# A change to a kernel

A Trainium2 kernel in raw Bass. Each change is traced through the code before it is run; then its result is given, and at the end why.

## The kernel

This version passes the check below. Parts that the changes do not touch are left out, as marked.

~~~python
from contextlib import ExitStack
import concourse.bass as bass
from concourse import mybir
P = 128
ALU = mybir.AluOpType
ACT = mybir.ActivationFunctionType
AX = mybir.AxisListType
F32 = mybir.dt.float32
F32R = mybir.dt.float32r
BF16 = mybir.dt.bfloat16
F16 = mybir.dt.float16
I32 = mybir.dt.int32
U32 = mybir.dt.uint32
MAGIC = 12582912.0
F16_BASE = 1536.0
F16_BITS = 26112.0
def moe_ffn(nc, x, xT, packed, w, b3, fwT, fbias, out, NB, G):
    T, H = x.shape
    E = b3.shape[0]
    C = T // P
    HK = H // P
    MK = (packed.shape[1] - NB - HK - HK * E - 3 * E) // (2 * E)
    M = MK * P
    WE = HK * M + MK * M + MK * H
    W2O, W3O = HK * M, HK * M + MK * M
    TW = 2 * P
    FULL = 2 * T // TW
    NT = FULL + 2 * (E - 2)
    NU = 2 * NT
    DUMMY = 2 * T
    CW = C * E
    SB = T // NB
    assert C * 2 == NB and SB * 2 == P and HK == 2 and MK == 4
    with ExitStack() as ctx:
        def sb(name, shape, dt=F32):
            return ctx.enter_context(nc.sbuf_tensor(name, shape, dt))
        def sem(name):
            return ctx.enter_context(nc.semaphore(name))
        pair_rows = nc.dram_tensor("pair_rows", [2 * T + 2 * P, H], F32, kind="Internal").ap()
        CH = 1024
        EC = WE // CH
        SLOT = 2 * WE
        FILL = 2 * EC
        W3_PIECES = MK * H // CH
# ... lines 45 to 48 left out
        stage = sb("stage", [P, 2 * WE])
        slots = [nc.alloc_sbuf_tensor_at(f"slot{n}", [P, SLOT], F32, offset=ring_at + n * SLOT * 4)
                 for n in range(2)] + room
        def slot_words(n, words):
            return slots[n][:, 0:words]
        x_feat = slot_words(1, HK * T).rearrange("p (k t) -> p k t", k=HK)
        x_tok = slot_words(3, C * H)
        GC = 4
        TG = GC * P
        NX = T // TG
        EX = E + 1
        DEEP = 4
# ... lines 61 to 63 left out
        HC = C // 2
        HALF = (P + NU) * HC // 2
# ... lines 66 to 73 left out
        CG = 4
        NG = C // CG
# ... lines 76 to 78 left out
        def tmp(words):
            taken[0] += words
            assert taken[0] <= scratch.shape[1]
            return scratch[:, taken[0] - words:taken[0]]
# ... lines 83 to 86 left out
        h1T = [sb(f"h1T_{n}", [P, MK * TW], F32R) for n in ("rounded", "rest")]
        h2T = [sb(f"h2T_{n}", [P, MK * TW], F32R) for n in ("rounded", "rest")]
# ... lines 89 to 95 left out
        def unpack(words, parts=P):
            at[0] += words
            return packed_sb[0:parts, at[0] - words:at[0]]
# ... lines 99 to 103 left out
        b1_col, b2_col = unpack(E * MK), unpack(E * MK)
# ... lines 105 to 136 left out
        first = small[:, 18 * C:19 * C]
# ... lines 138 to 146 left out
        slot = small[:, 0 * C:2 * C].rearrange("p (k c) -> p k c", k=2)
# ... lines 148 to 154 left out
        pace_i = sb("pace_i", [P, NT + 1], I32)
        pace_w1 = sb("pace_w1", [P, NT], I32)
        pace_w2 = sb("pace_w2", [P, NT + 1], I32)
# ... lines 158 to 181 left out
        bank = [ctx.enter_context(nc.psum_tensor(f"bank{n}", [P, 512], F32)) for n in range(8)]
        p_l1, p_l2, p_l3, p_t0 = bank[0:2], bank[2:4], bank[4], bank[5]
        p_rank, p_total, p_table = bank[0], bank[1], bank[6:8]
        p_gate, p_small = bank[6], bank[7]
        p_gateT, p_batch, p_first = bank[0:4], bank[4], bank[4]
        p_qT = [bank[0], bank[1]]
        p_out = [[bank[2], bank[3]], [bank[4], bank[5]]]
        packed_in = sem("packed_in")
        ffn_in = sem("ffn_in")
        bias_in = sem("bias_in")
        feat_in = [sem(f"feat_in{n}") for n in range(NX)]
        tok_in = sem("tok_in")
        squares_done, squares_added = sem("squares_done"), sem("squares_added")
        sums_rounded, sums_ready = sem("sums_rounded"), sem("sums_ready")
        gateT_done, gateT_copied, gateT_turned = sem("gateT_done"), sem("gateT_copied"), sem("gateT_turned")
        first_ready, first_done = sem("first_ready"), sem("first_done")
        side_copied = sem("side_copied")
        expert_in = [sem(f"expert_in{n}") for n in range(2)]
        slots_ready = sem("slots_ready")
        in_tile_ready, tokens_ready = sem("in_tile_ready"), sem("tokens_ready")
        rows_ready, rows_high = sem("rows_ready"), sem("rows_high")
        distances = sem("distances")
        raw_ready = sem("raw_ready")
        chunks_rounded = sem("chunks_rounded")
        chunks_done = sem("chunks_done")
        pool_step = sem("pool_step")
        ident_ready, consts_ready = sem("ident_ready"), sem("consts_ready")
# ... lines 209 to 224 left out
        paced = sem("paced")
# ... lines 226 to 231 left out
        gathered = [sem(f"gathered{n}") for n in range(2)]
        scattered = [sem(f"scattered{n}") for n in range(2)]
        t0_done, xt_rounded, xt_ready = sem("t0_done"), sem("xt_rounded"), sem("xt_ready")
        l1_done, h1_biased, h1T_rounded, h1T_ready = (
            sem("l1_done"), sem("h1_biased"), sem("h1T_rounded"), sem("h1T_ready"))
        l2_done, h2_biased, h2T_rounded, h2T_ready = (
            sem("l2_done"), sem("h2_biased"), sem("h2T_rounded"), sem("h2T_ready"))
# ... lines 239 to 249 left out
        PEEL = 2
        def turns(eng, body):
            for i in range(PEEL):
                body(0, i)
            with eng.Fori(0, (FULL - PEEL) // 2) as pair:
                body(2 * pair, PEEL)
                body(2 * pair, PEEL + 1)
            more = eng.value_load(extra[0:1, 0:1], min_val=0, max_val=NT - FULL)
            with eng.Fori(0, (NT - FULL) // 2) as pair:
                with eng.If(2 * pair < more):
                    body(2 * pair, FULL)
                with eng.If(2 * pair + 1 < more):
                    body(2 * pair, FULL + 1)
            body(more, FULL, True)
        def later(tile, n, first):
            return not isinstance(tile, int) or n >= first
        def raw_chunk(piece):
            at = piece % (2 * FILL) // FILL * WE + piece % EC * CH
            return stage[:, bass.ds(at, CH)]
        def group_of(ap, g):
            return ap[:, g * CG * H:(g + 1) * CG * H]
        block = ctx.enter_context(nc.Block())
        QC = C // 4
        def half(ap, n):
            return ap[:, n // 2, n % 2 * HC:(n % 2 + 1) * HC]
        def quarter(ap, n):
            return ap[:, n * QC * H:(n + 1) * QC * H].rearrange("p (c h) -> p c h", c=QC)
        def token_rows(dram, first_row, n):
            return dram[first_row + n * QC * P:first_row + (n + 1) * QC * P, :].rearrange("(c p) h -> p c h", p=P)
        @block.sync
        def _(sp):
            sp.dma_start(packed_sb[:, :], packed).then_inc(packed_in, 16)
            for g in range(NX):
                sp.dma_start(x_feat[:, :, g * TG:(g + 1) * TG],
                             xT[:, g * TG:(g + 1) * TG].rearrange("(k p) t -> p k t", p=P)).then_inc(feat_in[g], 16)
            def load_expert(e, slot):
                sp.dma_start(stage[:, slot * WE:(slot + 1) * WE], w[:, bass.ds(e * WE, WE)]).then_inc(expert_in[slot], 16)
            load_expert(0, 0)
            sp.wait_ge(expert_in[0], 16)
            sp.sem_inc(raw_ready, FILL)
            sp.wait_ge(gateT_turned, NX)
            sp.wait_ge(chunks_done, EC)
            sp.dma_start(ring[:, SLOT:2 * SLOT].bitcast(F32), ring[:, 0:SLOT].bitcast(F32)).then_inc(side_copied, 16)
            for g in range(NX):
                sp.dma_start(x_tok[:, g * GC * H:(g + 1) * GC * H].rearrange("p (c h) -> p c h", c=GC),
                             x[g * TG:(g + 1) * TG, :].rearrange("(c p) h -> p c h", p=P)).then_inc(tok_in, 16)
            sp.wait_ge(side_copied, 16)
            sp.sem_inc(chunks_rounded, EC)
            sp.sem_inc(chunks_done, EC)
            sp.wait_ge(put_ready, 1)
            for h in range(2):
                sp.wait_ge(gathered[h], 32)
            load_expert(1, 1)
            sp.wait_ge(expert_in[1], 16)
            sp.sem_inc(raw_ready, FILL)
            with sp.Fori(1, E // 2) as turn:
                for slot in range(2):
                    sp.wait_ge(chunks_done, turn * 2 * FILL + (slot - 1) * FILL)
                    load_expert(2 * turn + slot, slot)
                    sp.wait_ge(expert_in[slot], 16 * turn + 16)
                    sp.sem_inc(raw_ready, FILL)
            def wait_scatters(col):
                rows_done = sp.value_load(scatters[0:1, col:col + 1], min_val=16, max_val=16 * NT)
                sp.wait_ge(scattered[0], rows_done)
                sp.wait_ge(scattered[1], rows_done)
            wait_scatters(0)
            for n in range(4):
                sp.dma_start(quarter(y_low, n), token_rows(pair_rows, 0, n)).then_inc(low_in[n], 16)
                sp.wait_ge(low_in[n], 16)
            sp.wait_ge(chunks_done, FILL * E)
            for n in range(4):
                wait_scatters(2 + n if n < 3 else 1)
                sp.dma_start(quarter(y_high, n), token_rows(pair_rows, T, n)).then_inc(high_in[n], 16)
            out_v = out.rearrange("(g c p) h -> p g c h", p=P, c=CG)
# ... lines 324 to 329 left out
        def _(pool):
            steps = [0]
            def step(ins):
                steps[0] += 1
                ins.then_inc(pool_step, 1)
                pool.wait_ge(pool_step, steps[0])
            def one_on_diagonal(m):
                step(nc.gpsimd.affine_select(out=m[:, :], in_=m[:, :], compare_op=ALU.not_equal, fill=1.0, base=0,
                                             pattern=[[-1, P]], channel_multiplier=1))
# ... lines 339 to 352 left out
            def count(out_ap, pattern, base=0, mult=0):
                return nc.gpsimd.iota(out_ap, pattern=pattern, base=base, channel_multiplier=mult,
                                      allow_small_or_imprecise_dtypes=True)
# ... lines 356 to 365 left out
            def first_gather():
                pool.wait_ge(take_first, 1)
                for h in range(2):
                    nc.gpsimd.indirect_dma_start(
                        rows[h][:, :], None, x,
                        bass.IndirectOffsetOnAxis(ap=take_row[:, h:h + 1].bitcast(U32), axis=0)
                    ).then_inc(gathered[h], 16)
            first_gather()
            pool.wait_ge(tiles_counted, 1)
            quarters = incl[:, (E - 1) * C:E * C].rearrange("p (q c) -> p q c", c=QC)[:, 0:3, QC - 1]
            step(nc.gpsimd.tensor_scalar(scatters_f[:, 2:5], quarters, 1.0 / TW, 0.5 - 0.5 / TW, ALU.mult, ALU.add))
# ... lines 377 to 383 left out
            def gather(tile, n):
                i = tile + n
                pool.wait_ge(t0_done, i)
                for h in range(2):
                    nc.gpsimd.tensor_copy(take_now[h][:, :], take_row[:, bass.ds(2 * i + h, 1)]).then_inc(take_set, 1)
                for h in range(2):
                    pool.wait_ge(take_set, 2 * i)
                    pool.sem_inc(dma_go, 1)
                    nc.gpsimd.indirect_dma_start(
                        rows[h][:, :], None, x,
                        bass.IndirectOffsetOnAxis(ap=take_now[h][:, 0:1].bitcast(U32), axis=0)
                    ).then_inc(gathered[h], 16)
            def scatter(tile, n):
                i = tile + n
                if later(tile, n, 1):
                    for h in range(2):
                        pool.wait_ge(scattered[h], 16 * i)
                for h in range(2):
                    nc.gpsimd.tensor_copy(put_now[h][:, :], put_row[:, bass.ds(2 * i + h, 1)]).then_inc(put_set, 1)
                pool.wait_ge(y_ready, i + 1)
                for h in range(2):
                    pool.wait_ge(put_set, 2 * i + 2)
                    pool.sem_inc(dma_go, 1)
                    nc.gpsimd.indirect_dma_start(
                        pair_rows, bass.IndirectOffsetOnAxis(ap=put_now[h][:, 0:1].bitcast(U32), axis=0),
                        y[h][:, :], None).then_inc(scattered[h], 16)
            def add_bias(tile, n):
                part = x_res[:, bass.ds((tile + n) * H, H)]
                nc.gpsimd.tensor_tensor(part, part, fb_b[:, :], ALU.add).then_inc(res_biased, 1)
            gather(0, 1)
            def turn(tile, n, last=False):
                if isinstance(tile, int) and n == 0:
                    pool.wait_ge(take_ready, 1)
                    pool.wait_ge(ffn_in, 32)
                    pool.wait_ge(tok_in, 16 * NX)
                if not last:
                    gather(tile, n + 2)
                if n < FULL:
                    add_bias(tile, n)
                if isinstance(tile, int) and n == 1:
                    pool.wait_ge(put_ready, 1)
                if later(tile, n, 1):
                    scatter(tile, n - 1)
            turns(pool, turn)
            pool.wait_ge(low_scaled, 4)
            pool.wait_ge(high_scaled, 1)
            last = slice(3 * QC * H, C * H)
            nc.gpsimd.tensor_tensor(y_high[:, last], y_high[:, last], y_low[:, last], ALU.add).then_inc(high_summed, 1)
        @block.scalar
        def _(act):
            act.wait_ge(ident_ready, 1)
            nc.scalar.activation(root[:, 0:1], ident[:, 0:1], ACT.Sqrt)
            act.dma_start(fw_sb[:, :].rearrange("p (k o) -> p k o", k=HK),
                          fwT.rearrange("(k p) o -> p k o", p=P)).then_inc(ffn_in, 16)
            act.dma_start(fb_b[:, :], fbias.partition_broadcast(P)).then_inc(ffn_in, 16)
            def round_chunk(piece, side):
                nc.scalar.activation(ring[:, bass.ds(side * SLOT + piece % EC * (2 * CH), CH)],
                                     raw_chunk(piece), ACT.Copy).then_inc(chunks_rounded, 1)
            def square_group(g):
                act.wait_ge(feat_in[g], 16)
                if g >= DEEP:
                    act.wait_ge(squares_added, g - DEEP + 1)
                nc.scalar.activation(squares[g % DEEP], x_feat[:, :, g * TG:(g + 1) * TG], ACT.Square
                                     ).then_inc(squares_done, 1)
            def round_sums(g):
                act.wait_ge(squares_added, g + 1)
                if g >= DEEP:
                    act.wait_ge(gateT_done, g - DEEP + 1)
                nc.scalar.activation(sums_split[g % DEEP][0][:, :], square_sums[g % DEEP], ACT.Copy
                                     ).then_inc(sums_rounded, 1)
            def copy_gates(g):
                act.wait_ge(gateT_done, g + 1)
                if g >= DEEP:
                    act.wait_ge(gateT_turned, g - DEEP + 1)
                nc.scalar.activation(gateT[g % DEEP], p_gateT[g % DEEP][0:EX, :], ACT.Copy).then_inc(gateT_copied, 1)
            for g in range(NX + 2):
                if g < NX:
                    square_group(g)
                if 1 <= g <= NX:
                    round_sums(g - 1)
                if g >= 2:
                    copy_gates(g - 2)
                if 5 <= g < 5 + EC:
                    act.wait_ge(raw_ready, EC)
                    round_chunk(g - 5, 0)
            act.dma_start(b3_b[:, :], b3.rearrange("e m -> (e m)").partition_broadcast(P)).then_inc(bias_in, 16)
            act.wait_ge(mean_ready, 1)
            nc.scalar.activation(root[:, :], mean_sq[:, :], ACT.Sqrt).then_inc(root_ready, 1)
            act.wait_ge(slots_ready, 1)
            for n in range(2, 4):
                for c in range(HC):
                    last = nc.scalar.activation(onehot_r[n][:, c // 2, :, c % 2], each_r[:, :, 0], ACT.Square, scale=-1.0,
                                                bias=slot_high[:, (n - 2) * HC + c:(n - 2) * HC + c + 1])
                last.then_inc(distances, 1)
                act.wait_ge(distances, n - 1)
                nc.scalar.activation(onehot_r[n], onehot_r[n], ACT.Relu, scale=-1.0, bias=one_e[:, 0:1]
                                     ).then_inc(rows_high, 1)
            def expert(tile, n):
                if isinstance(tile, int) and n < 2:
                    return 0
                return act.value_load(tile_e[0:1, bass.ds(tile + n, 1)], min_val=0, max_val=E - 1)
            def hidden(tile, n, e, psum, bias, done, biased, dst, ready):
                i = tile + n
                for b in range(2):
                    act.wait_ge(done, 2 * i + b + 1)
                    for m in range(2):
                        part = psum[b][:, m * TW:(m + 1) * TW]
                        last = nc.scalar.activation(part, part, ACT.Relu, bias=bias[:, bass.ds(e * MK + (2 * b + m), 1)])
                    last.then_inc(biased, 1)
                    act.wait_ge(biased, 2 * i + b + 1)
                    nc.scalar.activation(dst[:, b * 2 * TW:(b + 1) * 2 * TW], psum[b][:, :], ACT.Copy).then_inc(ready, 1)
            def fill_some(tile, n):
                i = tile + n
                if isinstance(tile, int) and n == 0:
                    act.wait_ge(logits_ready, 1)
                    nc.scalar.activation(prob[:, :], prob[:, :], ACT.Exp).then_inc(exp_done, 1)
                    return
                done = act.value_load(pace_i[0:1, bass.ds(i, 1)], min_val=EC, max_val=FILL * E)
                goal = act.value_load(pace_i[0:1, bass.ds(i + 1, 1)], min_val=EC, max_val=FILL * E)
                w3_from = act.value_load(pace_w2[0:1, bass.ds(i + 1, 1)], min_val=EC - W3_PIECES,
                                         max_val=FILL * E - W3_PIECES)
                with act.If(done < goal):
                    with act.Fori(done, w3_from) as piece:
                        act.wait_ge(raw_ready, piece + 1)
                        round_chunk(piece, 1 - n % 2)
                    if later(tile, n, 1):
                        act.wait_ge(l3_done, i)
                    with act.Fori(w3_from, goal) as piece:
                        act.wait_ge(raw_ready, piece + 1)
                        round_chunk(piece, 1 - n % 2)
            def turn(tile, n, last=False):
                if isinstance(tile, int) and n == 1:
                    act.wait_ge(paced, 1)
                if not last:
                    e = expert(tile, n)
                    hidden(tile, n, e, p_l1, b1_col, l1_done, h1_biased, h1T[0], h1T_rounded)
                    fill_some(tile, n)
                    e = expert(tile, n)
                    hidden(tile, n, e, p_l2, b2_col, l2_done, h2_biased, h2T[0], h2T_rounded)
            turns(act, turn)
            for n in range(4):
                act.wait_ge(low_in[n], 16)
                for c in range(n * QC, (n + 1) * QC):
                    part = y_low[:, c * H:(c + 1) * H]
                    last = nc.scalar.activation(part, part, ACT.Copy, scale=pair_w[:, 0, c:c + 1])
                last.then_inc(low_scaled, 1)
            act.wait_ge(high_in[3], 16)
            for c in range(3 * QC, C):
# ... lines 532 to 541 left out
        def _(dve):
            steps = [0]
            V = nc.vector
            def step(ins):
                steps[0] += 1
                ins.then_inc(vec_step, 1)
                dve.wait_ge(vec_step, steps[0])
            def by_ce(ap):
                return ap.rearrange("p (c e) -> p c e", e=E)
            def over_e(ap):
                return ap.unsqueeze(2).to_broadcast([P, C, E])
            def split(piece, side):
                at = side * SLOT + piece % EC * (2 * CH)
                V.tensor_tensor(ring[:, bass.ds(at + CH, CH)], raw_chunk(piece), ring[:, bass.ds(at, CH)].bitcast(F32),
                                ALU.subtract).then_inc(chunks_done, 1)
            e_of = count_e[:, :].unsqueeze(1).to_broadcast([P, C, E])
            step(V.memset(f16_base[:, :], -F16_BASE))
# ... lines 559 to 575 left out
            def batch_gates():
                dve.wait_ge(cond_done, 1)
                dve.wait_ge(consts_ready, 1)
                step(V.tensor_tensor(gb[:, :], p_small[0:NB, 0:E], wgb_sb[:, :], ALU.add))
                step(V.tensor_tensor(gb[:, :], gb[:, :], ggb_sb[:, :], ALU.add))
                V.tensor_tensor(gb_col[:, :].rearrange("p (c e) -> p c e", e=E),
                                gb[:, :].unsqueeze(1).to_broadcast([NB, C, E]),
                                batch_col[:, :].unsqueeze(2).to_broadcast([NB, C, E]), ALU.mult).then_inc(gb_ready, 1)
                dve.wait_ge(ffn_in, 32)
                V.tensor_reduce(fsum[:, :], fw_sb[:, :], AX.X, ALU.add, apply_absolute_value=True
                                ).then_inc(fsum_ready, 1)
            def output_weights():
                dve.wait_ge(fsum_done, 1)
                step(V.tensor_scalar(w_scale[:, :], p_small[:, 16:17], 1.0 / (H * H), None, ALU.mult))
                step(V.tensor_scalar(thr[:, 0:1], w_scale[:, :], 0.5, None, ALU.mult))
                step(V.tensor_scalar(thr[:, 1:2], w_scale[:, :], -0.5, None, ALU.mult))
                step(V.tensor_scalar(fw_pos[:, :], fw_sb[:, :], thr[:, 0:1], None, ALU.is_gt))
                step(V.scalar_tensor_tensor(fw_pos[:, :], fw_sb[:, :], thr[:, 1:2], fw_pos[:, :],
                                            ALU.is_lt, ALU.subtract))
                step(V.tensor_scalar(fw_q[:, :, :].rearrange("p k o -> p (k o)"), fw_pos[:, :], -1.0, None,
                                     ALU.mult))
            def add_squares(g):
                dve.wait_ge(squares_done, g + 1)
                if g >= DEEP:
                    dve.wait_ge(sums_ready, g - DEEP + 1)
                V.tensor_tensor(square_sums[g % DEEP], squares[g % DEEP][:, 0, :], squares[g % DEEP][:, 1, :], ALU.add
                                ).then_inc(squares_added, 1)
            def rest_of_sums(g):
                dve.wait_ge(sums_rounded, g + 1)
                if g >= DEEP:
                    dve.wait_ge(gateT_done, g - DEEP + 1)
                rounded, rest = sums_split[g % DEEP]
                V.tensor_tensor(rest[:, :], square_sums[g % DEEP], rounded[:, :].bitcast(F32), ALU.subtract
                                ).then_inc(sums_ready, 1)
            for g in range(NX + 1):
# ... lines 611 to 618 left out
                elif g >= 6:
                    dve.wait_ge(chunks_rounded, g - 5)
                    split(g - 6, 0)
            dve.wait_ge(chunks_rounded, EC)
            split(EC - 1, 0)
            dve.wait_ge(gates_done, 1)
            dve.wait_ge(gateT_turned, NX)
            gates_of = p_gate[:, 0:C * EX].rearrange("p (c e) -> p c e", e=EX)
            V.tensor_scalar(mean_sq[:, :].unsqueeze(2), gates_of[:, :, E:EX], 1.0 / H, 1e-6, ALU.mult, ALU.add
# ... lines 628 to 636 left out
            def largest(values, peak, number, onehot):
                step(V.tensor_reduce(peak[:, :], by_ce(values[:, :]), AX.X, ALU.max))
                step(V.tensor_tensor(by_ce(t8[:, :]), by_ce(values[:, :]), over_e(peak[:, :]), ALU.is_equal))
                step(V.tensor_tensor(by_ce(t8[:, :]), by_ce(t8[:, :]), e_of, ALU.mult))
                step(V.tensor_reduce(number[:, :], by_ce(t8[:, :]), AX.X, ALU.min))
                step(V.tensor_tensor(by_ce(onehot[:, :]), e_of, over_e(number[:, :]), ALU.is_equal))
# ... lines 643 to 648 left out
            def pick(dst, onehot, values, product=t8):
                step(V.tensor_tensor(product[:, :], onehot[:, :], values[:, :], ALU.mult))
                step(V.tensor_reduce(dst, by_ce(product[:, :]), AX.X, ALU.add))
# ... lines 652 to 676 left out
            def pairs(ap, n):
                return ap.rearrange("p (c two) -> p c two", two=2).unsqueeze(2).to_broadcast([P, HC // 2, n, 2])
            def over_chunks(ap, n):
                return ap.unsqueeze(1).to_broadcast([P, HC // 2, n, 2])
            def tokens(n):
                return token_no[:, n % 2 * HC:(n % 2 + 1) * HC]
            def first_tiles_of(n):
                step(V.tensor_tensor(first_t[n], pairs(half(slot_t, n), 4), over_chunks(each_t[:, 0:4, :], 4), ALU.is_equal))
                V.tensor_tensor(first_t[n], first_t[n], pairs(tokens(n), 4), ALU.mult).then_inc(first_ready, 1)
            def tiles_of(n):
                V.tensor_tensor(onehot_t[n], pairs(half(slot_t, n), NU), over_chunks(each_t, NU),
                                ALU.is_equal).then_inc(in_tile_ready, 1)
                dve.wait_ge(in_tile_ready, n + 1)
                V.tensor_tensor(onehot_t[n], onehot_t[n], pairs(tokens(n), NU), ALU.mult).then_inc(tokens_ready, 1)
            def rows_of(n):
                V.tensor_tensor(onehot_r[n], pairs(half(slot_r, n), P), over_chunks(each_r, P),
                                ALU.is_equal).then_inc(rows_ready, 1)
# ... lines 694 to 697 left out
            def first_rows():
                dve.wait_ge(first_done, 1)
                step(V.tensor_copy(tab[:, 0:4], p_first[:, 0:4]))
                step(V.scalar_tensor_tensor(tab_x[:, 0:4], tab[:, 0:4], 0.0, tab[:, 0:4], ALU.is_le, ALU.add))
                V.tensor_scalar(take_row[:, 0:4], tab_x[:, 0:4], T / 2 - 1.0, None, ALU.add).then_inc(take_first, 1)
            first_rows()
            def pace_of_tiles():
                past_te = past[:, :].rearrange("p (t e) -> p t e", t=NT)
                ends = tile_end[:, 0:E - 1].unsqueeze(1).to_broadcast([P, NT, E - 1])
                step(V.tensor_tensor(past_te, count_t[:, 0:NT].unsqueeze(2).to_broadcast([P, NT, E - 1]), ends, ALU.is_ge))
                step(V.tensor_reduce(tile_x[:, :], past_te, AX.X, ALU.add))
                V.tensor_copy(tile_e[:, :], tile_x[:, :])
                step(V.tensor_tensor(pace[:, 1:NT], tile_x[:, 1:NT], tile_x[:, 0:NT - 1], ALU.add))
                for dst, pieces in ((pace_i, FILL), (pace_w2, FILL - W3_PIECES), (pace_w1, FILL - W2_PIECES - W3_PIECES)):
                    last = V.tensor_scalar(dst[:, 1:NT], pace[:, 1:NT], float(EC), float(pieces), ALU.mult, ALU.add)
                step(last)
                dve.sem_inc(paced, 1)
            def all_rows():
                dve.wait_ge(tables_done, 2)
                step(V.tensor_copy(tab[:, :], p_table[0][:, 0:NU]))
                step(V.tensor_tensor(tab[:, :], tab[:, :], p_table[1][:, 0:NU], ALU.add))
                step(V.scalar_tensor_tensor(tab_x[:, :], tab[:, :], 0.0, tab[:, :], ALU.is_le, ALU.add))
                V.tensor_scalar(take_row[:, 4:NU], tab_x[:, 4:NU], T / 2 - 1.0, None, ALU.add).then_inc(take_ready, 1)
            def results_rows():
                V.tensor_scalar(tab_k[:, :], p_table[1][:, 0:NU], 0.0, float(T), ALU.not_equal, ALU.mult)
                step(V.scalar_tensor_tensor(tab_v[:, :], tab[:, :], 0.0, dummy_no[:, :], ALU.is_equal, ALU.mult))
                step(V.tensor_tensor(tab_v[:, :], tab_v[:, :], tab_k[:, :], ALU.add))
                V.scalar_tensor_tensor(put_row[:, :], tab_x[:, :], T / 2 - 1.0, tab_v[:, :], ALU.add, ALU.add
                                       ).then_inc(put_ready, 1)
            def weights_of_pairs(part):
                if part == 0:
                    dve.wait_ge(exp_done, 1)
                    step(V.tensor_reduce(top[:, :], by_ce(prob[:, :]), AX.X, ALU.add))
                    step(V.reciprocal(top[:, :], top[:, :]))
                    step(V.tensor_tensor(by_ce(prob[:, :]), by_ce(prob[:, :]), over_e(top[:, :]), ALU.mult))
                elif part == 1:
                    pick(pair_w[:, 0, :], is_first, prob, is_first)
                elif part == 2:
                    pick(pair_w[:, 1, :], is_second, prob, is_second)
            dve.wait_ge(bias_in, 16)
            def rest_of_hidden(tile, n, psum, rounded, dst, ready):
                i = tile + n
                for b in range(2):
                    col = slice(b * 2 * TW, (b + 1) * 2 * TW)
                    dve.wait_ge(rounded, 2 * i + b + 1)
                    V.tensor_tensor(dst[1][:, col], psum[b][:, :], dst[0][:, col].bitcast(F32),
                                    ALU.subtract).then_inc(ready, 1)
            def split_some(tile, n):
                i = tile + n
                done = dve.value_load(pace_i[0:1, bass.ds(i, 1)], min_val=EC, max_val=FILL * E)
                goal = dve.value_load(pace_i[0:1, bass.ds(i + 1, 1)], min_val=EC, max_val=FILL * E)
                with dve.If(done < goal):
                    with dve.Fori(done, goal) as piece:
                        dve.wait_ge(chunks_rounded, piece + 1)
                        split(piece, 1 - n % 2)
            def features(tile, n):
                dve.wait_ge(t0_done, tile + n + 1)
                V.tensor_copy(xt[0][:, :], p_t0[:, :]).then_inc(xt_rounded, 1)
                dve.wait_ge(xt_rounded, tile + n + 1)
                V.tensor_tensor(xt[1][:, :], p_t0[:, :], xt[0][:, :].bitcast(F32), ALU.subtract).then_inc(xt_ready, 1)
            def results(tile, n):
                i = tile + n
                e = dve.value_load(tile_e[0:1, bass.ds(i, 1)], min_val=0, max_val=E - 1)
                dve.wait_ge(l3_done, i + 1)
                if later(tile, n, 1):
                    for h in range(2):
                        dve.wait_ge(scattered[h], 16 * i)
                V.tensor_tensor(y_both[:, :].rearrange("p (h o) -> p h o", h=2),
                                p_l3[:, :].rearrange("p (h o) -> p h o", h=2),
                                b3_b[:, bass.ds(e * H, H)].unsqueeze(1).to_broadcast([P, 2, H]),
                                ALU.add).then_inc(y_ready, 1)
            def turn(tile, n, last=False):
                if not last:
                    rest_of_hidden(tile, n, p_l1, h1T_rounded, h1T, h1T_ready)
                    features(tile, n + 1)
                if isinstance(tile, int) and n == 0:
                    all_rows()
                if later(tile, n, 1):
                    results(tile, n - 1)
                if not last:
                    if later(tile, n, 1):
                        split_some(tile, n)
                    rest_of_hidden(tile, n, p_l2, h2T_rounded, h2T, h2T_ready)
                if isinstance(tile, int) and n == 0:
                    results_rows()
                if isinstance(tile, int):
                    weights_of_pairs(2 * n)
                    weights_of_pairs(2 * n + 1)
            pace_of_tiles()
            V.tensor_tensor(by_ce(prob[:, :]), by_ce(prob[:, :]), over_e(top[:, :]), ALU.subtract
                            ).then_inc(logits_ready, 1)
            V.tensor_tensor(by_ce(is_first[:, :]), e_of, over_e(which[:, 0, :]), ALU.is_equal)
            step(V.tensor_tensor(by_ce(is_second[:, :]), e_of, over_e(which[:, 1, :]), ALU.is_equal))
# ... lines 791 to 794 left out
            dve.wait_ge(extra_ready, 1)
            turns(dve, turn)
            for n in range(4):
                part = slice(n * QC * H, (n + 1) * QC * H)
# ... lines 799 to 816 left out
            AHEAD = 4
            def round_group(g):
                part = group_of(y_high, g)
                V.tensor_scalar(part, part, i_inv[:, 0:1], MAGIC + F16_BITS, ALU.mult, ALU.add).then_inc(rounded, 1)
# ... lines 821 to 833 left out
        def _(pe):
            PE = nc.tensor
            def by_ec(ap):
                return ap[:, :].rearrange("p (c e) -> p e c", e=E)
            def keep_busy(n):
                for _ in range(n):
                    PE.matmul(p_t0[:, 0:P], ident[:, :], ident[:, :], start=True, stop=True)
# ... lines 841 to 845 left out
            def gates_by_expert(g):
                pe.wait_ge(feat_in[g], 16)
                if g >= DEEP:
                    pe.wait_ge(gateT_copied, g - DEEP + 1)
                for k in range(HK):
                    PE.matmul(p_gateT[g % DEEP][0:EX, :], wgf[:, k, 0:EX], x_feat[:, k, g * TG:(g + 1) * TG],
                              start=(k == 0), stop=False)
            def sums_by_expert(g):
                pe.wait_ge(sums_ready, g + 1)
                rounded, rest = sums_split[g % DEEP]
                PE.matmul(p_gateT[g % DEEP][0:EX, :], ninth[:, :], rounded[:, :], start=False, stop=False)
                PE.matmul(p_gateT[g % DEEP][0:EX, :], ninth[:, :], rest[:, :], start=False, stop=True
                          ).then_inc(gateT_done, 1)
            def gates_by_token(g):
                pe.wait_ge(gateT_copied, g + 1)
                for c in range(GC):
                    at = (g * GC + c) * EX
                    last = PE.transpose(p_gate[:, at:at + EX], gateT[g % DEEP][:, c * P:(c + 1) * P], ident[0:EX, 0:EX])
                last.then_inc(gateT_turned, 1)
# ... lines 865 to 883 left out
            def first_tables(n):
                pe.wait_ge(first_ready, n + 1)
                pe.wait_ge(rows_ready, n + 1)
                for c in range(HC):
                    last = PE.matmul(p_first[:, 0:4], onehot_r[n][:, c // 2, :, c % 2], first_t[n][:, c // 2, :, c % 2],
                                     start=(n == 0 and c == 0), stop=(n == 1 and c == HC - 1))
                if n == 1:
                    last.then_inc(first_done, 1)
            def tables(n):
                pe.wait_ge(tokens_ready, n + 1)
                if n >= 2:
                    pe.wait_ge(rows_high, n - 1)
                for c in range(HC):
                    last = PE.matmul(p_table[n // 2][:, 0:NU], onehot_r[n][:, c // 2, :, c % 2],
                                     onehot_t[n][:, c // 2, :, c % 2],
                                     start=(n % 2 == 0 and c == 0), stop=(n % 2 == 1 and c == HC - 1))
                if n % 2:
                    last.then_inc(tables_done, 1)
            first_tables(0)
            first_tables(1)
            tables(0)
            tables(1)
            def weights(side, first, k, width, col, cols):
                at = side * SLOT + (2 * CH * (first + k * width // CH) + k * width % CH + col)
                return ring[:, bass.ds(at, cols)], ring[:, bass.ds(at + CH, cols)]
            def wait_filled(tile, n, table, less):
                if isinstance(tile, int) and n < 2:
                    pe.wait_ge(chunks_done, (n + 1) * EC - less)
                else:
                    filled = pe.value_load(table[0:1, bass.ds(tile + n, 1)], min_val=EC - less, max_val=FILL * E - less)
                    pe.wait_ge(chunks_done, filled)
            pe.wait_ge(extra_ready, 1)
            def layer(psum, side, first, chunks, src, done):
                for m in range(MK):
                    dst = psum[m // 2][:, m % 2 * TW:(m % 2 + 1) * TW]
                    for k in range(chunks):
                        part = src[0][:, k * TW:(k + 1) * TW]
                        rounded, rest = weights(side, first, k, M, m * P, P)
                        PE.matmul(dst, rounded, part, start=(k == 0), stop=False)
                        PE.matmul(dst, rest, part, start=False, stop=False)
# ... lines 924 to 926 left out
                    if m % 2:
                        last.then_inc(done, 1)
            def transpose_rows(tile, n):
                for h in range(2):
                    pe.wait_ge(gathered[h], 16 * (tile + n + 1))
                    for k in range(HK):
                        last = PE.transpose(p_t0[:, k * TW + h * P:k * TW + (h + 1) * P],
                                            rows[h][:, k * P:(k + 1) * P], ident[:, :])
                last.then_inc(t0_done, 1)
            def results(tile, n, side):
                i = tile + n
                wait_filled(tile, n, pace_i, 0)
                pe.wait_ge(h2T_ready, 2 * i + 2)
                if later(tile, n, 1):
                    pe.wait_ge(y_ready, i)
                for h in range(2):
                    dst = p_l3[:, h * H:(h + 1) * H]
                    for k in range(MK):
                        rounded, rest = weights(side, W3O // CH, k, H, 0, H)
                        part = [t[:, k * TW + h * P:k * TW + (h + 1) * P] for t in h2T]
                        PE.matmul(dst, part[0], rounded, start=(k == 0), stop=False)
                        PE.matmul(dst, part[0], rest, start=False, stop=False)
                        last = PE.matmul(dst, part[1], rounded, start=False, stop=(k == MK - 1))
                last.then_inc(l3_done, 1)
            def turn(tile, n, last=False):
                i = tile + n
                if not last:
                    if isinstance(tile, int) and n == 1:
                        pe.wait_ge(paced, 1)
                    wait_filled(tile, n, pace_w1, W2_PIECES + W3_PIECES)
                    pe.wait_ge(xt_ready, i + 1)
                    layer(p_l1, n % 2, 0, HK, xt, l1_done)
                    if isinstance(tile, int) and n == 0:
                        tables(2)
                        tables(3)
                    transpose_rows(tile, n + 1)
                if later(tile, n, 1):
                    results(tile, n - 1, (tile + (n - 1)) % 2 if last else (n - 1) % 2)
                if not last:
                    wait_filled(tile, n, pace_w2, W3_PIECES)
                    pe.wait_ge(h1T_ready, 2 * i + 2)
                    layer(p_l2, n % 2, W2O // CH, MK, h1T, l2_done)
# ... lines 969 to 977 left out
            def transpose_group(g):
                pe.wait_ge(rounded, g + 1)
                if g >= 2:
                    pe.wait_ge(qT_ready, g - 1)
                pq = p_qT[g % 2][:, :].bitcast(BF16)
                for j in range(CG * HK):
                    last = PE.transpose(pq[:, j * P:(j + 1) * P], group_of(low_halves, g)[:, j * P:(j + 1) * P],
                                        ident16[:, :])
                last.then_inc(qT_done, 1)
# ... lines 987 to 1000 left out
def kernel(x, cond_256, L0_cond_rms_w, L0_cond_wg_W, L0_cond_wg_b, L0_cond_gg_W, L0_cond_gg_b, L0_cond_W1,
# ... lines 1002 to 1005 left out
    def np_(a):
        return np.asarray(a)
    x_rows = np_(x).reshape(-1, np_(x).shape[-1])
    E = np_(L0_cond_W1).shape[0]
    def chunks(a):
        a = np_(a)
        return a.reshape(E, a.shape[1] // 128, 128, a.shape[2]).transpose(2, 0, 1, 3).reshape(128, E, -1)
    def columns(a):
        return np_(a).reshape(E, -1, 128).transpose(2, 0, 1).reshape(128, -1)
    def on_partitions(a):
        a = np_(a)
        return np.concatenate([a, np.zeros((128 - a.shape[0], a.shape[1]), a.dtype)], axis=0)
    def repeated(a):
        return np.broadcast_to(np_(a)[None, :], (128, E))
    cond = np_(cond_256)
    NB, G = cond.shape
# ... lines 1022 to 1035 left out
    args = {name: nc.dram_tensor(f"in_{name}", a.shape, mybir.dt.from_np(a.dtype), kind="ExternalInput").ap()
            for name, a in arrays.items()}
    out = nc.dram_tensor("out_0", x_rows.shape, F32, kind="ExternalOutput").ap()
# ... lines 1039 to 1042 left out
~~~

## The check

Each version is built for the chip and then run in the instruction-level simulator with its race detector on. The run must end, and the outputs must be finite and agree with the reference within bounds. A version can fail by a data race, a semaphore race, a deadlock, NaN or inf, wrong values, a read of memory that it has not written, or a refusal by the build. The simulator fills memory that was never written with NaN and refuses most reads of bytes that still belong to an earlier tile. The race detector takes semaphore waits and drains, with what follows from them, as order. Queue order serves between TensorE's matmuls and transposes, except in the row-tile case below; on another engine it does not order a compute instruction's write after an earlier compute instruction's read, whatever the distance. It also counts as data races, when nothing orders them, two engines on one PSUM bank and 32-partition quadrant, reads included; two matmuls from different row tiles of one tiling mode into one bank and quadrant; and two Pool instructions in which different Q7 cores both read or both write the same 16 partitions, the cores being counted from each operand's start partition. A wait on an engine's compute instruction covers its earlier compute instructions. Most reads of SBUF or PSUM bytes last written under another tensor's name are refused, padding included.

## Change 1, to the kernel above

~~~diff
--- before.py
+++ after.py
@@ -190,12 +190,13 @@
         ffn_in = sem("ffn_in")
         bias_in = sem("bias_in")
         feat_in = [sem(f"feat_in{n}") for n in range(NX)]
-        tok_in = sem("tok_in")
+        tok_in = [sem(f"tok_in{n}") for n in range(NX)]
         squares_done, squares_added = sem("squares_done"), sem("squares_added")
         sums_rounded, sums_ready = sem("sums_rounded"), sem("sums_ready")
         gateT_done, gateT_copied, gateT_turned = sem("gateT_done"), sem("gateT_copied"), sem("gateT_turned")
         first_ready, first_done = sem("first_ready"), sem("first_done")
         side_copied = sem("side_copied")
+        piece_in = [sem(f"piece_in{n}") for n in range(EC)]
         expert_in = [sem(f"expert_in{n}") for n in range(2)]
         slots_ready = sem("slots_ready")
         in_tile_ready, tokens_ready = sem("in_tile_ready"), sem("tokens_ready")
@@ -282,23 +283,24 @@
             for g in range(NX):
                 sp.dma_start(x_feat[:, :, g * TG:(g + 1) * TG],
                              xT[:, g * TG:(g + 1) * TG].rearrange("(k p) t -> p k t", p=P)).then_inc(feat_in[g], 16)
+                if g >= NX - EC:
+                    piece = g - (NX - EC)
+                    sp.dma_start(raw_chunk(piece), w[:, piece * CH:(piece + 1) * CH]).then_inc(piece_in[piece], 16)
             def load_expert(e, slot):
                 sp.dma_start(stage[:, slot * WE:(slot + 1) * WE], w[:, bass.ds(e * WE, WE)]).then_inc(expert_in[slot], 16)
-            load_expert(0, 0)
-            sp.wait_ge(expert_in[0], 16)
-            sp.sem_inc(raw_ready, FILL)
             sp.wait_ge(gateT_turned, NX)
             sp.wait_ge(chunks_done, EC)
             sp.dma_start(ring[:, SLOT:2 * SLOT].bitcast(F32), ring[:, 0:SLOT].bitcast(F32)).then_inc(side_copied, 16)
+            sp.wait_ge(side_copied, 16)
+            sp.sem_inc(raw_ready, FILL)
+            sp.sem_inc(chunks_rounded, EC)
+            sp.sem_inc(chunks_done, EC)
+            for h in range(2):
+                sp.wait_ge(gathered[h], 32)
             for g in range(NX):
                 sp.dma_start(x_tok[:, g * GC * H:(g + 1) * GC * H].rearrange("p (c h) -> p c h", c=GC),
-                             x[g * TG:(g + 1) * TG, :].rearrange("(c p) h -> p c h", p=P)).then_inc(tok_in, 16)
-            sp.wait_ge(side_copied, 16)
-            sp.sem_inc(chunks_rounded, EC)
-            sp.sem_inc(chunks_done, EC)
+                             x[g * TG:(g + 1) * TG, :].rearrange("(c p) h -> p c h", p=P)).then_inc(tok_in[g], 16)
             sp.wait_ge(put_ready, 1)
-            for h in range(2):
-                sp.wait_ge(gathered[h], 32)
             load_expert(1, 1)
             sp.wait_ge(expert_in[1], 16)
             sp.sem_inc(raw_ready, FILL)
@@ -306,7 +308,7 @@
                 for slot in range(2):
                     sp.wait_ge(chunks_done, turn * 2 * FILL + (slot - 1) * FILL)
                     load_expert(2 * turn + slot, slot)
-                    sp.wait_ge(expert_in[slot], 16 * turn + 16)
+                    sp.wait_ge(expert_in[slot], 16 * turn + 16 * slot)
                     sp.sem_inc(raw_ready, FILL)
             def wait_scatters(col):
                 rows_done = sp.value_load(scatters[0:1, col:col + 1], min_val=16, max_val=16 * NT)
@@ -415,15 +417,19 @@
                 if isinstance(tile, int) and n == 0:
                     pool.wait_ge(take_ready, 1)
                     pool.wait_ge(ffn_in, 32)
-                    pool.wait_ge(tok_in, 16 * NX)
                 if not last:
                     gather(tile, n + 2)
+                if isinstance(tile, int) and n == 0:
+                    pool.wait_ge(tok_in[0], 16)
                 if n < FULL:
                     add_bias(tile, n)
                 if isinstance(tile, int) and n == 1:
                     pool.wait_ge(put_ready, 1)
                 if later(tile, n, 1):
                     scatter(tile, n - 1)
+                if isinstance(tile, int) and n == 1:
+                    for g in range(1, NX):
+                        pool.wait_ge(tok_in[g], 16)
             turns(pool, turn)
             pool.wait_ge(low_scaled, 4)
             pool.wait_ge(high_scaled, 1)
@@ -464,7 +470,7 @@
                 if g >= 2:
                     copy_gates(g - 2)
                 if 5 <= g < 5 + EC:
-                    act.wait_ge(raw_ready, EC)
+                    act.wait_ge(piece_in[g - 5], 16)
                     round_chunk(g - 5, 0)
             act.dma_start(b3_b[:, :], b3.rearrange("e m -> (e m)").partition_broadcast(P)).then_inc(bias_in, 16)
             act.wait_ge(mean_ready, 1)
@@ -492,34 +498,35 @@
                     last.then_inc(biased, 1)
                     act.wait_ge(biased, 2 * i + b + 1)
                     nc.scalar.activation(dst[:, b * 2 * TW:(b + 1) * 2 * TW], psum[b][:, :], ACT.Copy).then_inc(ready, 1)
-            def fill_some(tile, n):
+            def turn(tile, n, last=False):
+                if last:
+                    return
                 i = tile + n
-                if isinstance(tile, int) and n == 0:
+                fills = not (isinstance(tile, int) and n == 0)
+                if fills:
+                    if isinstance(tile, int) and n == 1:
+                        act.wait_ge(paced, 1)
+                    done = act.value_load(pace_i[0:1, bass.ds(i, 1)], min_val=EC, max_val=FILL * E)
+                    goal = act.value_load(pace_i[0:1, bass.ds(i + 1, 1)], min_val=EC, max_val=FILL * E)
+                    w3_from = act.value_load(pace_w2[0:1, bass.ds(i + 1, 1)], min_val=EC - W3_PIECES,
+                                             max_val=FILL * E - W3_PIECES)
+                e = expert(tile, n)
+                hidden(tile, n, e, p_l1, b1_col, l1_done, h1_biased, h1T[0], h1T_rounded)
+                if fills:
+                    with act.If(done < goal):
+                        with act.Fori(done, w3_from) as piece:
+                            act.wait_ge(raw_ready, piece + 1)
+                            round_chunk(piece, 1 - n % 2)
+                else:
                     act.wait_ge(logits_ready, 1)
                     nc.scalar.activation(prob[:, :], prob[:, :], ACT.Exp).then_inc(exp_done, 1)
-                    return
-                done = act.value_load(pace_i[0:1, bass.ds(i, 1)], min_val=EC, max_val=FILL * E)
-                goal = act.value_load(pace_i[0:1, bass.ds(i + 1, 1)], min_val=EC, max_val=FILL * E)
-                w3_from = act.value_load(pace_w2[0:1, bass.ds(i + 1, 1)], min_val=EC - W3_PIECES,
-                                         max_val=FILL * E - W3_PIECES)
-                with act.If(done < goal):
-                    with act.Fori(done, w3_from) as piece:
-                        act.wait_ge(raw_ready, piece + 1)
-                        round_chunk(piece, 1 - n % 2)
-                    if later(tile, n, 1):
+                hidden(tile, n, e, p_l2, b2_col, l2_done, h2_biased, h2T[0], h2T_rounded)
+                if fills:
+                    with act.If(done < goal):
                         act.wait_ge(l3_done, i)
-                    with act.Fori(w3_from, goal) as piece:
-                        act.wait_ge(raw_ready, piece + 1)
-                        round_chunk(piece, 1 - n % 2)
-            def turn(tile, n, last=False):
-                if isinstance(tile, int) and n == 1:
-                    act.wait_ge(paced, 1)
-                if not last:
-                    e = expert(tile, n)
-                    hidden(tile, n, e, p_l1, b1_col, l1_done, h1_biased, h1T[0], h1T_rounded)
-                    fill_some(tile, n)
-                    e = expert(tile, n)
-                    hidden(tile, n, e, p_l2, b2_col, l2_done, h2_biased, h2T[0], h2T_rounded)
+                        with act.Fori(w3_from, goal) as piece:
+                            act.wait_ge(raw_ready, piece + 1)
+                            round_chunk(piece, 1 - n % 2)
             turns(act, turn)
             for n in range(4):
                 act.wait_ge(low_in[n], 16)
@@ -742,12 +749,9 @@
                     dve.wait_ge(rounded, 2 * i + b + 1)
                     V.tensor_tensor(dst[1][:, col], psum[b][:, :], dst[0][:, col].bitcast(F32),
                                     ALU.subtract).then_inc(ready, 1)
-            def split_some(tile, n):
-                i = tile + n
-                done = dve.value_load(pace_i[0:1, bass.ds(i, 1)], min_val=EC, max_val=FILL * E)
-                goal = dve.value_load(pace_i[0:1, bass.ds(i + 1, 1)], min_val=EC, max_val=FILL * E)
-                with dve.If(done < goal):
-                    with dve.Fori(done, goal) as piece:
+            def split_some(n, first, end):
+                with dve.If(first < end):
+                    with dve.Fori(first, end) as piece:
                         dve.wait_ge(chunks_rounded, piece + 1)
                         split(piece, 1 - n % 2)
             def features(tile, n):
@@ -767,6 +771,13 @@
                                 b3_b[:, bass.ds(e * H, H)].unsqueeze(1).to_broadcast([P, 2, H]),
                                 ALU.add).then_inc(y_ready, 1)
             def turn(tile, n, last=False):
+                fills = later(tile, n, 1) and not last
+                i = tile + n
+                if fills:
+                    done = dve.value_load(pace_i[0:1, bass.ds(i, 1)], min_val=EC, max_val=FILL * E)
+                    goal = dve.value_load(pace_i[0:1, bass.ds(i + 1, 1)], min_val=EC, max_val=FILL * E)
+                    w3_from = dve.value_load(pace_w2[0:1, bass.ds(i + 1, 1)], min_val=EC - W3_PIECES,
+                                             max_val=FILL * E - W3_PIECES)
                 if not last:
                     rest_of_hidden(tile, n, p_l1, h1T_rounded, h1T, h1T_ready)
                     features(tile, n + 1)
@@ -775,9 +786,11 @@
                 if later(tile, n, 1):
                     results(tile, n - 1)
                 if not last:
-                    if later(tile, n, 1):
-                        split_some(tile, n)
+                    if fills:
+                        split_some(n, done, w3_from)
                     rest_of_hidden(tile, n, p_l2, h2T_rounded, h2T, h2T_ready)
+                    if fills:
+                        split_some(n, w3_from, goal)
                 if isinstance(tile, int) and n == 0:
                     results_rows()
                 if isinstance(tile, int):
@@ -902,7 +915,9 @@
             first_tables(0)
             first_tables(1)
             tables(0)
+            keep_busy(16)
             tables(1)
+            keep_busy(6)
             def weights(side, first, k, width, col, cols):
                 at = side * SLOT + (2 * CH * (first + k * width // CH) + k * width % CH + col)
                 return ring[:, bass.ds(at, cols)], ring[:, bass.ds(at + CH, cols)]
~~~

### Trace

1. Hunks in diff order.
 - Semaphores: `tok_in` becomes NX semaphores and `piece_in` adds EC.
 - SP start: expert 0 arrives as four `raw_chunk(piece)` loads behind the last four x_feat loads. `load_expert(0, 0)` and its waits go.
 - SP middle: side_copied wait, then `raw_ready`, `chunks_rounded` and `chunks_done` increments. The `gathered` waits move ahead of the x_tok loads.
 - SP loop: the wait becomes `16 * turn + 16 * slot`.
 - Pool: `tok_in` waits are split over turns 0 and 1.
 - ACT: `piece_in` wait replaces `raw_ready`; fill_some is split around the second `hidden`, with pace loads hoisted.
 - DVE: `split_some(n, first, end)` is called twice, with `done, w3_from` and `w3_from, goal`.
 - PE: `keep_busy(16)` and `keep_busy(6)` write `p_t0`, bank 5.

2. Sizes. HK=2, MK=4 and H=256 (HK*P) give M=512 and WE=1024+2048+1024=4096. CH=1024, so EC=4, FILL=8, SLOT=8192, W3_PIECES=1. W2_PIECES (its definition is left out) should be 2. The DVE loop over g up to NX splits g-6, then EC-1=3 separately, which fits NX=8, hence T=4096, C=32, FULL=32. "ninth" suggests E=8, and NT=32+12=44.

3. Does each piece of expert 0 reach the right bytes before ACT reads it? `raw_chunk(0..3)` is stage columns 0, 1024, 2048, 3072, and `w[:, piece*CH:...]` is the same range of expert 0. ACT at g=5..8 waits `piece_in[0..3]` at 16, one DMA per semaphore. DVE split waits `chunks_rounded`, which follows that ACT wait. Closed.

4. Are the `expert_in` counts right? Slot 0 first counts expert 2: turn 1, 16+0=16. Slot 1 has expert 1 at 16 and expert 3 at 32: 16+16=32. The last trip, turn 3, gives slot 0 48 (experts 2, 4, 6) and slot 1 64 (experts 1, 3, 5, 7). These match.

5. Can the moved `gathered` waits block x_tok for ever? The second gather is Pool's `gather(0, 1)`, ahead of `turns`. It waits `t0_done` 1, which needs the first gather and PE's first transpose (its call is in left-out lines). Only Pool's turn waits `tok_in`, after that gather. In turn 0 it issues `gather(0, 2)` and then waits `tok_in[0]`; no printed line on that path needs x_tok. Columns of tiles 0 and 1 lie in group 0 (GC=4), and the other groups are awaited at the end of turn 1, before tile 2. Closed.

6. Does keep_busy hurt bank 5? The printed bank list gives bank 5 only to `p_t0` and, at the end, `p_out`. DVE reads p_t0 after `t0_done`. The transposes of turn 0 follow on the PE queue; the Trainium skill's PSUM page states that matmuls start and complete in program order. With start=True no stale sum remains. No fault seen.

7. ACT's fill. With pace[i]=e_i+e_{i-1}, `pace_i` = 4*pace+8 and `pace_w2` = 4*pace+7. Both ACT loops sit inside `act.If(done < goal)`, so a turn with nothing to fill runs neither. When done=8 and goal=12, w3_from=11: pieces 8..10, then 11 after `l3_done`. The order is kept.

8. DVE's fill, first case with work: done=8, goal=12, w3_from=11. The first call runs 8..10, the second 11. `chunks_done` rises by 4. Correct.

9. DVE's fill with no work. Does the second call stay empty? Tiles i-1, i and i+1 of one expert give done=goal. Take e=0 for tiles 0, 1, 2 and turn n=1: done=`pace_i[1]`=8, goal=`pace_i[2]`=8, w3_from=`pace_w2[2]`=7. The first call tests 8<7 and is skipped. The second tests `first < end`, 7<8, and enters. The old guard `dve.If(done < goal)` is gone, and since goal - w3_from is always 1 for columns 1..NT-1, the second call always runs a piece. Here that is piece 7 again: `dve.wait_ge(chunks_rounded, 8)` is already met.

10. How often? At least 32 tiles over 8 experts means some expert has at least four consecutive tiles, so such a turn occurs with any routing.

11. What does the repeated split touch? `raw_chunk(7)` is 7%16//8*4096 + 3*1024 = stage column 3072, slot 0. It writes side 0, rest of piece 3, and increments `chunks_done` to 9. For the same turn SP waits `chunks_done` 1*16+(0-1)*8=8, already reached by the side copy, and loads expert 2 into stage slot 0. Nothing orders that DMA write with the extra DVE read: SP's 8 does not cover the repeat, and DVE waits only for ACT's old count. For a later expert the same holds: the repeat rereads a stage slot whose release count was reached by the first split.

12. Does PE's side also suffer? In turn 1 DVE has waited `l3_done` 1 before the repeat, so the W3 read of tile 0 is past, and tile 2's W3 read follows `h2T_ready`. The overwritten side is therefore ordered. However, `chunks_done` stays one too high per idle turn. A later `wait_filled` for W1, whose other wait `xt_ready` precedes the splits, then passes before the last pieces are split. SP's slot-reuse waits pass early as well.

13. Values: if expert 2 has landed, piece 7 becomes expert 2's raw minus expert 0's rounded words, and wrong W3 rests follow.

14. Weighing. The repeated split is met with any routing, and its stage read stands unordered against the SP load, with early PE reads of the ring behind it. Wrong values are a consequence that depends on timing. The forecast is a data race.

Verdict before the run: it fails with a data race (chance of passing: 4 in 100).

### Result

The version failed with a data race.

~~~text
RaceCondition: Single-core race (core 0)
READ(stage) without proper synchronization with prior op WRITE(stage) that updates expert_in0 to 16, but this READ only waited on expert_in0 >= 0. The prior op is SDMA packets on HWDGE queue of SP (qSPDynamicHW) engines 0,1,2,3,4,5,6,7,8,9,10,11,12,13,14,15 (#23 on engine 0).
Prior Instruction I-104 :  SP DMACopy out=[dt.float32@stage_set:[[8192, 128], [1, 4096]], R64[SP_bcreg0_lo:SP_bcreg0_hi]] in=[dt.float32@in_w_set:R[SP_tmp_102][[32768, 128], [1, 4096]], R64[SP_bcreg0_lo:SP_bcreg0_hi]] queue=qSPDynamicHW mode=Copy oob_is_err=True cce_op=AluOpType.bypass single_packet=False ant_dge_precooked=True  update:S[expert_in0]+=16
Current Instruction I-2238 : DVE TensorTensor out=[dt.float32r@ring_set:R[DVE_tmp_2265][[16384, 128], [1, 1024]]] in=[dt.float32@stage_set:R[DVE_tmp_2253][[8192, 128], [1, 1024]], dt.float32@ring_set:R[DVE_tmp_2259][[16384, 128], [1, 1024]]] op=AluOpType.subtract  update:S[chunks_done]++1
~~~

## Trying a fix

Steps 9 to 11 found it. `I-104` is SP's load of expert 2 into `stage` slot 0, raising `expert_in0` to 16; `I-2238` is DVE's `split`, here the repeat of piece 7, which waited only for `expert_in0` 0. Both `split_some` calls need the guard `done < goal`.

~~~diff
--- before.py
+++ after.py
@@ -750,6 +750,6 @@
                     V.tensor_tensor(dst[1][:, col], psum[b][:, :], dst[0][:, col].bitcast(F32),
                                     ALU.subtract).then_inc(ready, 1)
-            def split_some(n, first, end):
-                with dve.If(first < end):
+            def split_some(n, first, end, done, goal):
+                with dve.If(done < goal):
                     with dve.Fori(first, end) as piece:
                         dve.wait_ge(chunks_rounded, piece + 1)
@@ -788,8 +788,8 @@
                 if not last:
                     if fills:
-                        split_some(n, done, w3_from)
+                        split_some(n, done, w3_from, done, goal)
                     rest_of_hidden(tile, n, p_l2, h2T_rounded, h2T, h2T_ready)
                     if fills:
-                        split_some(n, w3_from, goal)
+                        split_some(n, w3_from, goal, done, goal)
                 if isinstance(tile, int) and n == 0:
                     results_rows()
~~~

With `done` equal to `goal` both calls are now skipped, so no piece is split twice and `chunks_done` ends at 64. Otherwise `goal - done` is at least 4, so `w3_from` lies above `done` and the two ranges meet without overlap, as on ACT. `done` stays live through the DVE turn, a small register risk. The remaining risk is a second fault in the moved loads or waits; the printed counts and orders show none. Chance of passing: 87 in 100.

The patched version passed the check.

The run confirms that the guarded version passes in the simulator; it was not run on a chip. The patch cures the fault, adds no wait and keeps the change's split fill. "Both `split_some` calls need the guard" overstates it: for columns 1 to NT-1 the first call already skipped idle turns. "The repeat of piece 7" is loose too: DVE had not split piece 7, which SP's `sem_inc` counted. "At least 4" assumes column NT, set on left-out lines.

## Why change 1 failed

The deciding rule comes from the message: a read needs proper synchronization with the earlier DMA write, here a wait that covers SP's load. Before the change the one loop ran inside `dve.If(done < goal)`, so a turn with nothing to fill read no stage bytes, and each piece that it did read had its own `chunks_rounded` count behind the load.

A chip could be harmed too (not run): the Trainium skill's DMA page gives only the full completion count as proof that data landed, and the extra `chunks_done` increments are real there.

The trace in hindsight. The forecast was right, by the real cause. Step 9 decided it: `pace_w2[2]`=7 against `goal`=8 on a turn with no work.

Step 11's "For a later expert the same holds" is false for experts 6 and 7: `sp.Fori(1, E // 2)` ends at turn 3, so no later expert is loaded into their `stage` slots. Step 14's "met with any routing" holds for the repeat, while the reported race on `stage` needs a later load into the same slot. Step 9's "piece 7 again" and step 11's "ACT's old count" are inexact for expert 0: SP's `sem_inc` calls after the side copy counted pieces 4 to 7, and they also brought `chunks_rounded` from ACT's 4 to 8. In turn 1 the extra split redoes piece 3's words on side 0.

Step 2's E=8 rested on a name. The message's 32768-word row of `in_w_set`, at 4096 per expert, confirms 8. T comes from the shape of `x`, which is not printed; the call behind step 5's first transpose is on left-out lines. Step 12's count drift, not named by the message, is absent from the patched version, whose run also clears steps 4 to 6 in the simulator.

To carry over. When one guarded loop is split into two calls, run each new guard with the values of a turn that has no work; bounds taken from two different tables can leave one piece where the old guard left none.
